# A change to a kernel

A Trainium2 kernel in Tile for eight cores. Each change is traced through the code before it is run; then its result is given, and at the end why.

## The inputs

From the reference program:

~~~python
kernel_name = 'mk_adaln_d1_jaxref_r4_f0587b'
~~~

The reference program's inputs, by name, type and shape, before any split over the cores:

~~~text
L0_attn_x: bfloat16 [4, 2048, 256]
L0_attn_Wq: bfloat16 [256, 256]
L0_attn_bq: bfloat16 [256]
L0_attn_Wk: bfloat16 [256, 256]
L0_attn_bk: bfloat16 [256]
L0_attn_Wv: bfloat16 [256, 256]
L0_attn_bv: bfloat16 [256]
L0_attn_Wo: bfloat16 [256, 256]
L0_attn_bo: bfloat16 [256]
L0_attn_rel_key: bfloat16 [512, 16]
L0_ffn_gate_w: bfloat16 [8, 256]
L0_ffn_gate_b: bfloat16 [8]
L0_ffn_w1: bfloat16 [8, 256, 256]
L0_ffn_b1: bfloat16 [8, 256]
L0_ffn_w2: bfloat16 [8, 256, 256]
L0_ffn_b2: bfloat16 [8, 256]
L0_ffn_w3: bfloat16 [8, 256, 256]
L0_ffn_b3: bfloat16 [8, 256]
L0_c: bfloat16 [4, 256]
L0_wmod: bfloat16 [256, 1536]
~~~

## The kernel

This version passes the check below. Lines that stand in the diff are not repeated here, as marked.

~~~python
from collections import deque
import concourse.bass as bass
import concourse.tile as tile
from concourse import mybir
AF = mybir.ActivationFunctionType
ALU = mybir.AluOpType
BF = mybir.dt.bfloat16
F32 = mybir.dt.float32
U32 = mybir.dt.uint32
I32 = mybir.dt.int32
PSUM = bass.MemoryType.PSUM
NT = 8
EPS = 1e-5
BIG = 3.0e38
def input_shard_spec():
    b = ("core_a", "core_b")
    return {"L0_attn_x": (b, None, None), "L0_c": (b, None)}
def bc(ap, axis, n):
    a = ap.unsqueeze(axis)
    shape = list(a.shape)
    shape[axis] = n
    return a.to_broadcast(shape)
def kernel(tc, ins, outs):
    nc = tc.nc
    V, S, G, PE = nc.vector, nc.scalar, nc.gpsimd, nc.tensor
    x = ins["L0_attn_x"]
    out = outs[0]
    rho_sp = nc.sync.partition_id() % 2
    rho_pool = nc.gpsimd.partition_id() % 2
    rho_dve = nc.vector.partition_id() % 2
    from contextlib import ExitStack
    with ExitStack() as es:
# ... lines 33 to 39 stand in the diff
            return psM.tile(shape, dt, name=name, tag="m")
        ev = [nc.dram_tensor(f"ev{t}", [128, 8, 256], BF) for t in range(NT)]
        cwd = [nc.dram_tensor(f"cwd{t}", [8, 128], BF) for t in range(NT)]
        es.enter_context(tc.manual_schedule(engines={PE.engine, S.engine, V.engine, G.engine}))
        xn = {}
        def load_x(t):
            a = wk.tile([128, 2, 256], BF, name="xn", tag="xn", bufs=3)
            nc.sync.dma_start(out=a[:], in_=x[0, 256 * t:256 * t + 256, :].rearrange("(b p) f -> p b f", p=128))
            xn[t] = a
        def load(nm, shape, src, pl=cst, eng=nc.sync, **kw):
            a = pl.tile(shape, BF, name=nm, **kw)
            eng.dma_start(out=a[:], in_=src)
            return a
# ... lines 53 to 66 stand in the diff
        stk = cst.tile([NB, 128], BF, name="stk")
        nc.sync.dma_start(out=stk[0:16, :], in_=ins["L0_ffn_b1"][:, :].rearrange("e (k p) -> (e k) p", p=128))
# ... lines 69 to 75 stand in the diff
        nc.sync.dma_start(
            out=xo[:].unsqueeze(2),
            in_=x[0].rearrange("(t n two) f -> n t two f", two=2, t=NT)[:, :, bass.ds(rho_sp, 1), :])
        load_x(2)
        gw = load("gw", [8, 256], ins["L0_ffn_gate_w"][:, :])
        gb8 = load("gb8", [128, 8], ins["L0_ffn_gate_b"][None, :].to_broadcast([128, 8]))
        W = {}
        for i in (1, 2, 3):
            W[i] = cst.tile([128, 8, 2, 256], BF, name=f"w{i}")
            for e in range(0, 8, 2):
                nc.sync.dma_start(out=W[i][:, e:e + 2],
                                  in_=ins[f"L0_ffn_w{i}"][e:e + 2].rearrange("e (k p) o -> p e k o", p=128))
        b3 = load("b3", [8, 256], ins["L0_ffn_b3"][:, :])
        def wmod(k, lo, n):
            assert lo % 512 + n <= 512
            return wmc[lo // 512][:, k, lo % 512:lo % 512 + n]
        idf = cst.tile([128, 128], F32, name="idf")
        V.memset(idf[:], 1.0)
        G.affine_select(out=idf[:], in_=idf[:], pattern=[[-1, 128]], compare_op=ALU.is_equal, fill=0.0,
                        base=0, channel_multiplier=1)
        idb = cst.tile([128, 128], BF, name="idb")
# ... lines 97 to 104 stand in the diff
        V.tensor_scalar(i2[:], ii[:], 4, 1, ALU.logical_shift_right, ALU.bitwise_and)
        par = cst.tile([128, 2], F32, name="par")
        for c in range(2):
            V.tensor_scalar(par[:, c:c + 1], i2[:], c, None, ALU.is_equal)
# ... lines 109 to 118 stand in the diff
            G.affine_select(out=W0[:], in_=W0[:], pattern=[[1, 130]], compare_op=ALU.is_ge, fill=0.0,
                            base=0, channel_multiplier=-1)
            G.tensor_copy(msk[:], W0[:, bass.ds(rho_pool, 64, 2)])
            for b0, b1 in ((0, 2), (2, 16)):
                G.memset(Vh[:, b0:b1, :, 16:17], 1.0)
                G.memset(Vh[:, b0:b1, 16, 0:16], 0.0)
            G.iota(iota8[:], pattern=[[1, 8]], base=0, channel_multiplier=0, allow_small_or_imprecise_dtypes=True)
        msk = cst.tile([128, 64], BF, name="msk")
        Kt = cst.tile([128, 2, 2048], BF, name="Kt")
        Vt = cst.tile([128, 16, 17 * 17], BF, name="Vt")
        Vh = Vt[:].rearrange("p b (h d) -> p b h d", d=17)
# ... lines 130 to 138 stand in the diff
                    PE.matmul(p[:, m:m + 1], wmod(k, lo + 128 * m, 128), silb[:, k:k + 1],
                              start=(k == 0), stop=(k == 1))
        def ln(srcs, dst, t0=False):
            nb = len(srcs)
            mv = wk.tile([128, nb, 2], F32, name="mv", tag="mv", bufs=3)
            for b in range(nb):
                st = wk.tile([128, 6], F32, name="st", tag="st", bufs=4)
                V.bn_stats(st[:], srcs[b])
                V.bn_aggr(mv[:, b, :], st[:])
            ve = wk.tile([128, nb], F32, name="ve", tag="ve", bufs=3)
            rs = wk.tile([128, nb], F32, name="rs", tag="rs", bufs=3)
            G.tensor_scalar(ve[:], mv[:, :, 1], EPS, None, ALU.add)
            G.tensor_tensor(rs[:], ve[:], mhalf[:, 0:nb], ALU.pow)
            def fin():
# ... lines 153 to 164 stand in the diff
            def a():
                if t + 2 < NT and t > 0:
                    load_x(t + 2)
                xh = wk.tile([128, 2, 256], BF, name="xh", tag="xh")
                st["fin"] = ln([xn[t][:, b, :] for b in range(2)], [xh[:, b, :] for b in range(2)])
                st["xh"] = xh
            def a2():
                st["fin"]()
            def b():
                xh = st["xh"]
                p = ps([128, 2, 2, 128], BF, name="pxT")
                for k in range(2):
                    for b in range(2):
                        PE.transpose(p[:, k, b, :], xh[:, b, 128 * k:128 * k + 128], idb[:])
                hT = wk.tile([128, 2, 256], BF, name="hT", tag="hT")
                for k in range(2):
                    src = p[:, k].rearrange("p b n -> p (b n)")
                    if first and k == 1:
                        S.activation(hT[:, k, :], src, AF.Identity, bias=mA[:, k:k + 1], scale=mA[:, 2 + k:3 + k])
                    else:
                        V.tensor_scalar(hT[:, k, :], src, mA[:, 2 + k:3 + k], mA[:, k:k + 1], ALU.mult, ALU.add)
                hq = wk.tile([128, 2, 128], BF, name="hq", tag="hq")
                V.tensor_copy(hq[:], hT[:, :, bass.ds(rho_dve, 128, 2)])
                st["hT"], st["hq"] = hT, hq
            def kk():
                hT = st["hT"]
                p = ps([128, 2, 256], name="pK")
                for j in range(2):
                    for k in range(2):
                        PE.matmul(p[:, j, :], Wk[:, k, 128 * j:128 * j + 128], hT[:, k, :],
                                  start=(k == 0), stop=(k == 1))
                if first:
                    S.copy(Kt[:, :, 256 * t:256 * t + 256], p[:])
                else:
# ... lines 199 to 218 stand in the diff
                for b in range(2):
                    for k in range(2):
# ... lines 221 to 262 stand in the diff
                def g():
# ... lines 264 to 282 stand in the diff
                p = ps([128, NB], BF, name="pst")
                PE.transpose(p[:], stk[:], idb[0:NB, 0:NB])
                bT = cst.tile([128, NB], BF, name="bT")
                V.tensor_copy(bT[:], p[:])
                D["bT"] = bT
                p = ps([128, 4], name="pmB")
                modmm(p, 768, 4)
                mB = cst.tile([128, 4], F32, name="mB")
                V.tensor_copy(mB[:, 0:2], p[:, 0:2])
                V.tensor_scalar(mB[:, 2:4], p[:, 2:4], 1.0, None, ALU.add)
                D["mB"] = mB
            def gate(nm, lo):
                def f():
                    p = ps([128, 256], name="pg")
                    for k in range(2):
                        PE.matmul(p[:], silb[:, k:k + 1].to_broadcast([128, 128]), wmod(k, lo, 256),
                                  start=(k == 0), stop=(k == 1))
                    s = wk.tile([128, 256], F32, name="gs", tag="gs", bufs=1)
                    V.tensor_scalar(s[:], p[:], 0.0, None, ALU.is_ge)
                    g = cst.tile([128, 256], F32, name=nm)
                    V.scalar_tensor_tensor(g[:], p[:], 0.25, s[:], ALU.max, ALU.mult)
                    V.tensor_scalar(s[:], p[:], 0.0, None, ALU.is_lt)
                    a = wk.tile([128, 256], F32, name="gabs", tag="gabs", bufs=1)
                    V.scalar_tensor_tensor(a[:], p[:], -0.25, s[:], ALU.min, ALU.mult)
                    G.tensor_tensor(g[:], g[:], a[:], ALU.add)
                    D[nm] = g
                return f
            def b():
                bT = D["bT"]
                p = ps([128, 256], name="pbo")
                for k in range(2):
                    PE.matmul(p[:], bT[:, 32 + k:33 + k].to_broadcast([128, 128]), Wo[:, k, :],
                              start=(k == 0), stop=(k == 1))
                s = wk.tile([128, 256], F32, name="bos", tag="gs", bufs=1)
                V.tensor_tensor(s[:], p[:], bo[:], ALU.add)
                D["gbo"] = cst.tile([128, 256], F32, name="gbo")
                V.tensor_tensor(D["gbo"][:], s[:], D["ga"][:], ALU.mult)
                p = ps([128, 2, 8], BF, name="pgw")
                for k in range(2):
                    PE.transpose(p[:, k, :], gw[:, 128 * k:128 * k + 128], idb[0:8, 0:8])
                D["gwT"] = cst.tile([128, 2, 8], F32, name="gwT")
                V.tensor_copy(D["gwT"][:], p[:])
            return [(a, .6), (gate("ga", 512), .3), (b, .4), (gate("gb", 1280), .3)]
        def late_moe():
            def a():
                bT = D["bT"]
                nb1 = cst.tile([128, 8, 2], BF, name="nb1")
                V.tensor_scalar(nb1[:].rearrange("p e k -> p (e k)"), bT[:, 0:16], -1.0, None, ALU.mult)
                D["nb1"] = nb1
                p = ps([128, 8, 2], name="pb2")
                for e in range(8):
                    for m in range(2):
                        for k in range(2):
                            PE.matmul(p[:, e, m:m + 1], W[2][:, e, k, 128 * m:128 * m + 128],
                                      bT[:, 2 * e + k:2 * e + k + 1], start=(k == 0), stop=(k == 1))
                b2p = cst.tile([128, 8, 2], F32, name="b2p")
                V.tensor_tensor(b2p[:].rearrange("p e m -> p (e m)"), p[:].rearrange("p e m -> p (e m)"),
                                bT[:, 16:32], ALU.add)
                nb2 = cst.tile([128, 8, 2], F32, name="nb2")
                V.tensor_scalar(nb2[:], b2p[:], -1.0, None, ALU.mult)
                D["nb2"] = nb2
                ZB = cst.tile([128, 8, 2, 8], BF, name="ZB")
                G.memset(ZB[:], 0.0)
                for e in range(8):
                    G.tensor_copy(ZB[:, e, :, e], b2p[:, e, :])
                D["ZB"] = ZB
            def b():
                p = ps([8, 256], name="pb3")
                for e in range(8):
                    for k in range(2):
                        PE.matmul(p[:], D["ZB"][:, e, k, :], W[3][:, e, k, :],
                                  start=(e == 0 and k == 0), stop=(e == 7 and k == 1))
                b3p = cst.tile([8, 256], BF, name="b3p")
                V.tensor_tensor(b3p[:], p[:], b3[:], ALU.add)
                D["b3p"] = b3p
            return [(a, 1.8), (b, 1.7)]
        X2, H2, CWB, CWT = {}, {}, {}, {}
        def post_tasks(t):
            st = {}
            def a():
                p = ps([128, 2, 2, 4, 32], BF, name="pOt")
                for m in range(4):
                    PE.transpose(p[:, m // 2, m % 2].rearrange("p r c -> p (r c)"), OT[t][:, m, :], idb[:])
                rl = wk.tile([128, 2, 2, 4], F32, name="rl", tag="rl")
                V.reciprocal(rl[:].rearrange("p c j r -> p (c j) r"), p[:, :, :, :, 16].rearrange("p c j r -> p (c j) r"))
                at = wk.tile([128, 2, 4, 2, 16], BF, name="at", tag="at")
                for j in range(2):
                    V.tensor_tensor(at[:, j].rearrange("p r c d -> p c r d"), p[:, :, j, :, 0:16],
                                    bc(rl[:, :, j], 3, 16), ALU.mult)
                st["at"] = at
                xb = wk.tile([128, 256], F32, name="xb", tag="xb")
                G.tensor_tensor(xb[:], xo[:, t, :], D["gbo"][:], ALU.add)
                st["xb"] = xb
            def b():
                af = st["at"][:].rearrange("p j r c d -> p (j r c d)")
                p = ps([128, 2, 128], BF, name="paT")
                for k in range(2):
                    PE.transpose(p[:, k, :], af[:, 128 * k:128 * k + 128], idb[:])
                aT = wk.tile([128, 2, 128], BF, name="aT", tag="aT")
                V.tensor_copy(aT[:], p[:])
                st["aT"] = aT
            def c():
                p = ps([128, 256], name="pWo")
                for k in range(2):
                    PE.matmul(p[:], st["aT"][:, k, :], Wo[:, k, :], start=(k == 0), stop=(k == 1))
                tmp = wk.tile([128, 256], F32, name="tmp", tag="tmp", bufs=1)
                V.tensor_tensor(tmp[:], p[:], D["ga"][:], ALU.mult)
                X2[t] = wk.tile([128, 256], F32, name="x2", tag="x2", bufs=4)
                V.tensor_tensor(X2[t][:], tmp[:], st["xb"][:], ALU.add)
                xh = wk.tile([128, 256], F32, name="xh2", tag="xh2")
                st["fin"] = ln([X2[t][:]], [xh[:]])
                st["xh"] = xh
            def c2():
                st["fin"]()
            def d():
                p = ps([128, 2, 128], name="ph2")
                for k in range(2):
                    PE.transpose(p[:, k, :], st["xh"][:, 128 * k:128 * k + 128], idf[:])
                h32 = wk.tile([128, 2, 128], F32, name="h32", tag="h32")
# ... lines 402 to 409 stand in the diff
                for k in range(2):
                    PE.matmul(p[:], st["h32"][:, k, :], D["gwT"][:, k, :], start=(k == 0), stop=(k == 1))
                lg = wk.tile([128, 8], F32, name="lg", tag="lg")
                V.tensor_tensor(lg[:], p[:], gb8[:], ALU.add)
                mx = wk.tile([128, 8], F32, name="mx", tag="mx")
                V.max(mx[:], lg[:])
                nm = wk.tile([128, 1], F32, name="nm", tag="nm")
                V.tensor_scalar(nm[:], mx[:, 0:1], -1.0, None, ALU.mult)
                ix = wk.tile([128, 8], U32, name="ix", tag="ix")
                V.max_index(ix[:], mx[:], lg[:])
                ixf = wk.tile([128, 2], F32, name="ixf", tag="ixf")
                V.tensor_copy(ixf[:], ix[:, 0:2])
                ex = wk.tile([128, 8], F32, name="ex", tag="ex")
                sm = wk.tile([128, 1], F32, name="sm", tag="sm")
                S.activation(ex[:], lg[:], AF.Exp, bias=nm[:], accum_out=sm[:])
                st.update(ex=ex, sm=sm, ixf=ixf)
            def e2():
                ex, sm, ixf = st["ex"], st["sm"], st["ixf"]
                rc = wk.tile([128, 1], F32, name="rc", tag="rc")
                V.reciprocal(rc[:], sm[:])
                pr = wk.tile([128, 2], F32, name="pr", tag="pr")
                V.tensor_scalar(pr[:], ex[:, 0:2], rc[:], None, ALU.mult)
                c1 = wk.tile([128, 8], F32, name="c1", tag="c1")
                V.tensor_scalar(c1[:], iota8[:], ixf[:, 0:1], pr[:, 0:1], ALU.is_equal, ALU.mult)
                c2 = wk.tile([128, 8], F32, name="c2", tag="c2")
                V.tensor_scalar(c2[:], iota8[:], ixf[:, 1:2], pr[:, 1:2], ALU.is_equal, ALU.mult)
                cw = wk.tile([128, 8], BF, name="cw", tag="cw")
                V.tensor_tensor(cw[:], c1[:], c2[:], ALU.add)
                st["cw"] = cw
            def f():
                p = ps([8, 128], BF, name="pcw")
# ... lines 441 to 510 stand in the diff
        pr0[1][0]()
        p = ps([128, 4], name="pmA")
# ... lines 513 to 589 stand in the diff
            pv.popleft()[0]()
        while post or moe:
            if post:
                post.popleft()[0]()
            for _ in range(2):
                if moe:
                    moe.popleft()[0]()
        for f, _ in moe_tasks(NT - 1):
            f()
~~~

## The check

Each version is built for the chip and then run in the instruction-level simulator with its race detector on. The run must end, and the outputs must be finite and agree with the reference within bounds. A version can fail by a data race, a semaphore race, a deadlock, NaN or inf, wrong values, a read of memory that it has not written, or a refusal by the build. The simulator fills memory that was never written with NaN and refuses most reads of bytes that still belong to an earlier tile. Tile gives a tile its slot at its first write; tiles of one tag take their slots in the order in which the code first writes them, while other ready work may be reordered; a deadlock over slots is found when the kernel is built.

## Change 1, to the kernel above

~~~diff
--- before.py
+++ after.py
@@ -33,7 +33,8 @@
         pool = lambda name, bufs, **k: es.enter_context(tc.tile_pool(name=name, bufs=bufs, **k))
         cst = pool("cst", 1)
         wk = pool("wk", 2)
-        pp = pool("pp", 38)
+        pn = pool("pn", 2)
+        pf = pool("pf", 24)
         psS = pool("psS", 3, space=PSUM)
         psM = pool("psM", 2, space=PSUM)
         def ps(shape, dt=F32, name="m"):
@@ -53,14 +54,14 @@
         load_x(0)
         cT = load("cT", [128, 2], ins["L0_c"][0, :].rearrange("(k p) -> p k", p=128), eng=nc.scalar)
         wm_src = ins["L0_wmod"][:, :].rearrange("(k p) o -> p k o", p=128)
-        wmc = [load("wmod0", [128, 2, 512], wm_src[:, :, 0:512], pp, nc.scalar, tag="P")]
+        wmc = [load("wmod0", [128, 2, 512], wm_src[:, :, 0:512], pf, nc.scalar, tag="F")]
         rk = ins["L0_attn_rel_key"]
         rkt = load("rkt", [128, 4, 16], rk[:, :].rearrange("(b p) d -> p b d", p=128))
         R0 = load("R0", [128, 16], rk[0:1, :].to_broadcast([128, 16]))
         wsrc = lambda nm: ins["L0_attn_" + nm][:, :].rearrange("(k p) o -> p k o", p=128)
         Wk = load("Wk", [128, 2, 256], wsrc("Wk"))
         Wq = load("Wq", [128, 2, 256], wsrc("Wq"), eng=nc.scalar)
-        bqr = load("bqr", [1, 256], ins["L0_attn_bq"][None, :], eng=nc.scalar)
+        bqT = load("bqT", [128, 2], ins["L0_attn_bq"][:].rearrange("(j p) -> p j", p=128), eng=nc.scalar)
         Wv = load("Wv", [128, 2, 256], wsrc("Wv"))
         load_x(1)
         NB = 34
@@ -69,7 +70,7 @@
         nc.sync.dma_start(out=stk[16:32, :], in_=ins["L0_ffn_b2"][:, :].rearrange("e (k p) -> (e k) p", p=128))
         nc.sync.dma_start(out=stk[32:34, :], in_=ins["L0_attn_bv"][:].rearrange("(k p) -> k p", p=128))
         for i in (1, 2):
-            wmc.append(load(f"wmod{i}", [128, 2, 512], wm_src[:, :, 512 * i:512 * i + 512], pp, tag="P"))
+            wmc.append(load(f"wmod{i}", [128, 2, 512], wm_src[:, :, 512 * i:512 * i + 512], pf, tag="F"))
         Wo = load("Wo", [128, 2, 256], wsrc("Wo"))
         bo = load("bo", [128, 256], ins["L0_attn_bo"][None, :].to_broadcast([128, 256]))
         xo = cst.tile([128, NT, 256], BF, name="xo")
@@ -97,8 +98,6 @@
         G.tensor_copy(idb[:], idf[:])
         mhalf = cst.tile([128, 2], F32, name="mhalf")
         V.memset(mhalf[:], -0.5)
-        one1 = cst.tile([1, 1], BF, name="one1")
-        V.memset(one1[:], 1.0)
         ii = cst.tile([128, 1], I32, name="ii")
         G.iota(ii[:], pattern=[[0, 1]], base=0, channel_multiplier=1)
         i2 = cst.tile([128, 1], I32, name="i2")
@@ -109,10 +108,14 @@
         RTp = cst.tile([128, 832], BF, name="RTp")
         V.memset(RTp[:, 0:160], 0.0)
         V.memset(RTp[:, 672:832], 0.0)
-        psel = cst.tile([128, 2, 256], BF, name="psel")
-        nsel = cst.tile([128, 64, 2], BF, name="nsel")
-        V.tensor_copy(psel[:], bc(par[:], 2, 256))
-        V.tensor_copy(nsel[:], bc(par[:], 1, 64))
+        sel8 = cst.tile([128, 8, 8, 16], BF, name="sel8")
+        G.tensor_copy(sel8[:], bc(idb[:].rearrange("p (i d) -> p i d", d=16), 2, 8))
+        i3 = cst.tile([128, 1], I32, name="i3")
+        V.tensor_scalar(i3[:], ii[:], 4, None, ALU.logical_shift_right)
+        i4 = cst.tile([128, 16, 8], I32, name="i4")
+        G.iota(i4[:], pattern=[[0, 16], [1, 8]], base=0, channel_multiplier=0)
+        mask8 = cst.tile([128, 128], BF, name="mask8")
+        V.tensor_tensor(mask8[:], i3[:].to_broadcast([128, 128]), i4[:].rearrange("p a b -> p (a b)"), ALU.is_equal)
         def late_early():
             W0 = cst.tile([128, 130], F32, name="W0")
             G.memset(W0[:], 1.0)
@@ -130,9 +133,8 @@
         iota8 = cst.tile([128, 8], F32, name="iota8")
         silb = cst.tile([128, 2], BF, name="silb")
         mA = cst.tile([128, 4], F32, name="mA")
-        bqT = cst.tile([128, 4], F32, name="bqT")
         T = cst.tile([128, 768], BF, name="T")
-        QZ, B2 = {}, {}
+        QZ, B8 = {}, {}
         def modmm(p, lo, n):
             for m in range(n):
                 for k in range(2):
@@ -153,12 +155,6 @@
                 for b in range(nb):
                     V.tensor_scalar(dst[b], srcs[b], mv[:, b, 0:1], rs[:, b:b + 1], ALU.subtract, ALU.mult)
             return fin
-        Wqd = cst.tile([128, 2, 2, 8, 2, 16], BF, name="Wqd")
-        wqd = lambda k, m: Wqd[:, k].rearrange("p c a w d -> p (c a w d)")[:, 128 * m:128 * m + 128]
-        bqd = cst.tile([1, 2, 8, 2, 16], BF, name="bqd")
-        def dup(dst, src, eng):
-            for w in range(2):
-                eng(dst[:, :, :, w, :], src.rearrange("p (a c d) -> p c a d", c=2, d=16))
         def proj_tasks(t):
             st = {}
             first = t == 0
@@ -199,20 +195,27 @@
                     V.tensor_copy(Kt[:, :, 256 * t:256 * t + 256], p[:])
             def q():
                 hq = st["hq"]
-                p = ps([128, 2, 2, 128], name="pQ")
-                for m in range(4):
+                p = ps([128, 2, 128], name="pQ")
+                for j in range(2):
                     for k in range(2):
-                        PE.matmul(p[:, m // 2, m % 2, :], wqd(k, m), hq[:, k, :], start=(k == 0), stop=(k == 1))
-                Q = wk.tile([128, 2, 2, 128], BF, name="Q", tag="Q", bufs=1)
-                V.tensor_tensor(Q[:].rearrange("p c j n -> p (c j) n"), p[:].rearrange("p c j n -> p (c j) n"),
-                                bc(bqT[:], 2, 128), ALU.add)
+                        PE.matmul(p[:, j, :], Wq[:, k, 128 * j:128 * j + 128], hq[:, k, :], start=(k == 0), stop=(k == 1))
+                Q = wk.tile([128, 2, 128], BF, name="Q", tag="Q")
+                V.tensor_tensor(Q[:], p[:], bc(bqT[:], 2, 128), ALU.add)
+                st["Q"] = Q
                 QZ[t] = wk.tile([128, 2, 2, 128], BF, name="QZ", tag="QZ")
-                B2[t] = wk.tile([128, 2, 2, 128], BF, name="B2", tag="B2")
-                E = V
-                E.tensor_tensor(QZ[t][:].rearrange("p c j n -> p c (j n)"), Q[:].rearrange("p c j n -> p c (j n)"),
-                                psel[:], ALU.mult)
-                E.tensor_tensor(B2[t][:].rearrange("p c j n -> p (c j) n"), Q[:].rearrange("p c j n -> p (c j) n"),
-                                bc(nsel[:].rearrange("p a b -> p (a b)"), 1, 4), ALU.mult)
+                for c in range(2):
+                    V.tensor_scalar(QZ[t][:, c], Q[:], par[:, c:c + 1], None, ALU.mult)
+            def s8(r):
+                def f():
+                    if r == 0:
+                        B8[t] = wk.tile([128, 4, 2, 2, 128], BF, name="B8", tag="B8")
+                    p = ps([128, 2, 256], name="pS8")
+                    for c in range(2):
+                        PE.matmul(p[:, c, :], sel8[:, 2 * r + c].rearrange("p a d -> p (a d)"),
+                                  st["Q"][:].rearrange("p j n -> p (j n)"), start=True, stop=True)
+                    V.tensor_tensor(B8[t][:, r].rearrange("p c j n -> p (c j) n"),
+                                    p[:].rearrange("p c (j n) -> p (c j) n", j=2), bc(mask8[:], 1, 4), ALU.mult)
+                return f
             def v():
                 hT = st["hT"]
                 p = ps([128, 2, 256], name="pV")
@@ -221,42 +224,60 @@
                         PE.matmul(p[:, b, :], hT[:, k, 128 * b:128 * b + 128], Wv[:, k, :],
                                   start=(k == 0), stop=(k == 1))
                 V.tensor_copy(Vh[:, 2 * t:2 * t + 2, 0:16, 0:16], p[:].rearrange("p b (h d) -> p b h d", h=16))
-            return [(a, 0.0), (a2, 0.0), (b, 0.3), (kk, .45), (q, .45), (v, .45)]
-        P = {}
-        def scores(t, d):
-            us = [0, 1] if d <= 2 * t else [1]
-            near = d <= 4
-            s = [psS.tile([128, 2, 4, 2, 64], F32, name="s", tag="s") for _ in range(2)]
+            return [(a, 0.0), (a2, 0.0), (b, 0.3), (q, .25)], [(kk, .45), (s8(0), .23), (s8(1), .23), (v, .45), (s8(2), .23), (s8(3), .23)]
+        PN, PF = {}, {}
+        def steps(t):
+            nn = min(5, 2 * t + 1)
+            out = [("far", kb) for kb in range(2 * t - 4)]
+            out.append(("half", nn))
+            return out + [("near", d) for d in range(nn - 1, -1, -1)]
+        def scores(t, kind, i):
+            s = [psS.tile([128, 2, 4, 128], F32, name="s", tag="s") for _ in range(2)]
+            if kind == "far":
+                ops = [(i, slice(0, 128), slice(0, 128))]
+            else:
+                ops = [(2 * t + u - i, slice(64 * u, 64 * u + 64), slice(64 - 64 * u, 128 - 64 * u))
+                       for u in ([1] if kind == "half" else [1, 0])]
+            bias = kind == "near" or (kind == "half" and i <= 4)
             for j in range(2):
-                for u in us:
-                    kb = 2 * t + u - d
+                for kb, qs, os in ops:
                     for r in range(4):
-                        PE.matmul(s[r // 2][:, r % 2].rearrange("p (c j) u n -> p c j u n", c=2)[:, :, j, u, :],
+                        PE.matmul(s[r // 2][:, r % 2].rearrange("p (c j) n -> p c j n", c=2)[:, :, j, os],
                                   Kt[32 * r:32 * r + 32, j, 128 * kb:128 * kb + 128],
-                                  QZ[t][32 * r:32 * r + 32, :, j, 64 * u:64 * u + 64],
-                                  start=(j == 0 and u == us[0]), stop=not near, tile_position=(32 * r, 0),
+                                  QZ[t][32 * r:32 * r + 32, :, j, qs],
+                                  start=(j == 0 and kb == ops[0][0]), stop=not bias, tile_position=(32 * r, 0),
                                   skip_group_check=True)
-            if near:
-                u0 = us[0]
-                for a in range(32):
-                    w0 = 640 - 4 * a - 128 * d
+            if bias:
+                for a in range(8):
+                    w0 = 640 - 16 * a - 128 * i
                     for r in range(4):
-                        PE.matmul(s[r // 2][:, r % 2, :, u0:, 2 * a:2 * a + 2],
-                                  T[32 * r:32 * r + 32, w0:w0 + 128],
-                                  B2[t][32 * r:32 * r + 32].rearrange("p c j (u n) -> p (c j) u n", u=2)[:, :, u0:, 2 * a:2 * a + 2],
-                                  start=False, stop=True, tile_position=(32 * r, 0), skip_group_check=True)
-            P[t, d] = []
+                        o = s[r // 2][:, r % 2].rearrange("p m (u n) -> p m u n", u=2)
+                        b = B8[t][:, r].rearrange("p c j (u n) -> p (c j) u n", u=2)
+                        for u in ([1] if kind == "half" else [None]):
+                            if u is None:
+                                PE.matmul(o[:, :, :, 8 * a:8 * a + 8], T[:, w0:w0 + 128], b[:, :, ::-1, 8 * a:8 * a + 8],
+                                          start=False, stop=True, skip_group_check=True)
+                            else:
+                                PE.matmul(o[:, :, 0, 8 * a:8 * a + 8], T[:, w0:w0 + 128], b[:, :, 1, 8 * a:8 * a + 8],
+                                          start=False, stop=True, skip_group_check=True)
             for X in range(2):
-                pt = pp.tile([128, 2, 4, 2, 64], BF, name="P", tag="P")
-                if us[0] == 0:
-                    S.activation(pt[:].rearrange("p r j u n -> p (r j u n)"),
-                                 s[X][:].rearrange("p r j u n -> p (r j u n)"), AF.Exp, scale=0.25)
+                if kind == "far":
+                    pt = pf.tile([128, 8, 128], BF, name="F", tag="F")
+                    PF.setdefault((t, i), []).append(pt)
+                    S.activation(pt[:].rearrange("p a n -> p (a n)"), s[X][:].rearrange("p r m n -> p (r m n)"),
+                                 AF.Exp, scale=0.25)
+                    continue
+                if (t, X) not in PN:
+                    PN[t, X] = pn.tile([128, 8, 6 * 128], BF, name="N", tag="N")
+                dst = PN[t, X]
+                src = s[X][:].rearrange("p r m n -> p (r m) n")
+                if kind == "half":
+                    S.activation(dst[:, :, 128 * i + 64:128 * i + 128], src[:, :, 0:64], AF.Exp, scale=0.25)
                 else:
-                    S.activation(pt[:, :, :, 1, :], s[X][:, :, :, 1, :], AF.Exp, scale=0.25)
-                if d == 0:
-                    v = pt[:].rearrange("p r j u n -> p (r j u) n")
-                    V.tensor_tensor(v, v, bc(msk[:], 1, 16), ALU.mult)
-                P[t, d].append(pt)
+                    S.activation(dst[:, :, 128 * i + 64:128 * i + 192], src, AF.Exp, scale=0.25)
+                    if i == 0:
+                        v = dst[:, :, 64:192].rearrange("p a (u n) -> p a u n", u=2)
+                        V.tensor_tensor(v, v, bc(bc(msk[:], 1, 2), 1, 8), ALU.mult)
         OT = {}
         def pv_tasks(t):
             def f(m):
@@ -264,19 +285,24 @@
                     c, j = m // 2, m % 2
                     if m == 0:
                         OT[t] = wk.tile([128, 4, 128], BF, name="OT", tag="OT")
-                    o = ps([128, 2, 64], name="pO")
-                    for d in range(2 * t + 2):
-                        for u in ([0, 1] if d <= 2 * t else [1]):
-                            kb = 2 * t + u - d
-                            for r in range(4):
-                                h = 8 * j + 2 * r + c
-                                PE.matmul(o[32 * r:32 * r + 32, u, :], Vt[:, kb, 17 * h:17 * h + 32],
-                                          P[t, d][r // 2][:, r % 2, m, u, :],
-                                          start=(d == 0 and u == 0), stop=(kb == 0), tile_position=(0, 32 * r),
-                                          skip_group_check=True)
-                    V.tensor_copy(OT[t][:, m, :], o[:].rearrange("p u n -> p (u n)"))
+                    o = ps([128, 128], name="pO")
+                    top = 2 * t + 1
+                    for kb in range(top + 1):
+                        far = kb < 2 * t - 4
+                        qs = slice(64, 128) if kb == top else slice(0, 128)
+                        for r in range(4):
+                            h = 8 * j + 2 * r + c
+                            if far:
+                                mov = PF[t, kb][r // 2][:, 4 * (r % 2) + m, :]
+                            else:
+                                sl = top - kb
+                                mov = PN[t, r // 2][:, 4 * (r % 2) + m, 128 * sl + qs.start:128 * sl + 128]
+                            PE.matmul(o[32 * r:32 * r + 32, qs], Vt[:, kb, 17 * h:17 * h + 32], mov,
+                                      start=(kb == 0), stop=(kb >= top - 1), tile_position=(0, 32 * r),
+                                      skip_group_check=True)
+                    V.tensor_copy(OT[t][:, m, :], o[:])
                 return g
-            return [(f(m), .2 + .065 * (2 * t + 1.5)) for m in range(4)]
+            return [(f(m), .2 + .06 * (2 * t + 2)) for m in range(4)]
         D = {}
         def late_consts():
             def a():
@@ -402,8 +428,10 @@
                 for k in range(2):
                     V.tensor_scalar(h32[:, k, :], p[:, k, :], D["mB"][:, 2 + k:3 + k], D["mB"][:, k:k + 1],
                                     ALU.mult, ALU.add)
-                H2[t] = wk.tile([128, 2, 128], BF, name="h2T", tag="h2T", bufs=4)
-                V.tensor_copy(H2[t][:], h32[:])
+                g0, n, _ = grp[t]
+                if t == g0:
+                    H2[g0] = wk.tile([128, 2, 256], BF, name="h2T", tag="h2T", bufs=3)
+                G.tensor_copy(H2[g0][:, :, 128 * (t - g0):128 * (t - g0) + 128], h32[:])
                 st["h32"] = h32
             def e():
                 p = ps([128, 8], name="pgate")
@@ -441,70 +469,90 @@
                 PE.transpose(p[:], st["cw"][:], idb[:])
                 CWT[t] = wk.tile([8, 128], BF, name="cwT", tag="cwT", bufs=4)
                 V.tensor_copy(CWT[t][:], p[:])
-                CWB[t] = wk.tile([128, 8, 128], BF, name="cwb", tag="cwb", bufs=4)
+                g0, n, _ = grp[t]
+                if t == g0:
+                    CWB[g0] = wk.tile([128, 8, 256], BF, name="cwb", tag="cwb", bufs=2)
                 nc.sync.dma_start(out=cwd[t][:, :], in_=CWT[t][:])
-                nc.sync.dma_start(out=CWB[t][:], in_=cwd[t][:, :].unsqueeze(0).to_broadcast([128, 8, 128]))
+                nc.sync.dma_start(out=CWB[g0][:, :, 128 * (t - g0):128 * (t - g0) + 128],
+                                  in_=cwd[t][:, :].unsqueeze(0).to_broadcast([128, 8, 128]))
             return [(a, .4), (b, .2), (c, .3), (c2, 0.), (d, .5), (e, .2), (e2, 0.), (f, .1)]
-        def moe_tasks(t):
+        grp = {}
+        for g0, n in ((0, 2), (2, 2), (4, 2), (6, 1), (7, 1)):
+            for t in range(g0, g0 + n):
+                grp[t] = (g0, n, 2 // n)
+        def moe_tasks(t0):
+            _, n, ne = grp[t0]
+            nt = 128 * n
             h1, h2 = {}, {}
-            def l1(e2):
+            def layer(i, e0, src):
+                p = ps([128, ne, 2, nt], name=f"pl{i}")
+                for ee in range(ne):
+                    for m in range(2):
+                        for k in range(2):
+                            PE.matmul(p[:, ee, m, :], W[i][:, e0 + ee, k, 128 * m:128 * m + 128], src(ee, k),
+                                      start=(k == 0), stop=(k == 1))
+                return p[:].rearrange("p e m n -> p (e m) n")
+            def relu(dst, p, nb, e0):
+                V.tensor_tensor(dst[:].rearrange("p e m n -> p (e m) n"), p,
+                                bc(nb[:, e0:e0 + ne, :].rearrange("p e m -> p (e m)"), 2, nt), ALU.max)
+            def l1(e0):
                 def f():
-                    p = ps([128, 2, 2, 128], name="pl1")
-                    for ee in range(2):
-                        for m in range(2):
-                            for k in range(2):
-                                PE.matmul(p[:, ee, m, :], W[1][:, 2 * e2 + ee, k, 128 * m:128 * m + 128],
-                                          H2[t][:, k, :], start=(k == 0), stop=(k == 1))
-                    h1[e2] = wk.tile([128, 2, 2, 128], BF, name="h1", tag="h1", bufs=4)
-                    V.tensor_tensor(h1[e2][:].rearrange("p e m n -> p (e m) n"),
-                                    p[:].rearrange("p e m n -> p (e m) n"),
-                                    bc(D["nb1"][:, 2 * e2:2 * e2 + 2, :].rearrange("p e m -> p (e m)"), 2, 128), ALU.max)
+                    p = layer(1, e0, lambda ee, k: H2[t0][:, k, 0:nt])
+                    h1[e0] = wk.tile([128, ne, 2, nt], BF, name="h1", tag="h1", bufs=4)
+                    relu(h1[e0], p, D["nb1"], e0)
                 return f
-            def l2(e2):
+            def l2(e0):
                 def f():
-                    p = ps([128, 2, 2, 128], name="pl2")
-                    for ee in range(2):
-                        for m in range(2):
-                            for k in range(2):
-                                PE.matmul(p[:, ee, m, :], W[2][:, 2 * e2 + ee, k, 128 * m:128 * m + 128],
-                                          h1[e2][:, ee, k, :], start=(k == 0), stop=(k == 1))
-                    hh = wk.tile([128, 2, 2, 128], BF, name="hh", tag="hh", bufs=2)
-                    V.tensor_tensor(hh[:].rearrange("p e m n -> p (e m) n"),
-                                    p[:].rearrange("p e m n -> p (e m) n"),
-                                    bc(D["nb2"][:, 2 * e2:2 * e2 + 2, :].rearrange("p e m -> p (e m)"), 2, 128), ALU.max)
-                    h2[e2] = wk.tile([128, 2, 2, 128], BF, name="h2", tag="h2", bufs=6)
-                    G.tensor_tensor(h2[e2][:], hh[:], bc(CWB[t][:, 2 * e2:2 * e2 + 2, :], 2, 2), ALU.mult)
+                    p = layer(2, e0, lambda ee, k: h1[e0][:, ee, k, :])
+                    hh = wk.tile([128, ne, 2, nt], BF, name="hh", tag="hh", bufs=2)
+                    relu(hh, p, D["nb2"], e0)
+                    h2[e0] = wk.tile([128, ne, 2, nt], BF, name="h2", tag="h2", bufs=9)
+                    G.tensor_tensor(h2[e0][:], hh[:], bc(CWB[t0][:, e0:e0 + ne, 0:nt], 2, 2), ALU.mult)
                 return f
             st = {}
-            def l3():
-                p = ps([128, 256], name="pl3")
-                for e in range(8):
-                    for k in range(2):
-                        PE.matmul(p[:], h2[e // 2][:, e % 2, k, :], W[3][:, e, k, :],
-                                  start=(e == 0 and k == 0), stop=False)
-                PE.matmul(p[:], CWT[t][:], D["b3p"][:], start=False, stop=True)
-                y = wk.tile([128, 256], F32, name="y", tag="y", bufs=1)
-                V.tensor_tensor(y[:], p[:], D["gb"][:], ALU.mult)
-                mine = wk.tile([128, 256], BF, name="mine", tag="mine")
-                V.tensor_tensor(mine[:], y[:], X2[t][:], ALU.add)
-                st["mine"] = mine
-            def send():
-                inc = cc.remote_dma_broadcast_einops(ev[t][:, :, :], st["mine"][:], remote_sem=cc.sems[t],
-                                                     repeat="R p f -> p R f" if False else "R p f -> S p R f")
-                cc.wait_inc(cc.sems[t], inc, acquire=[ev[t][:, :, :]])
-                nc.sync.dma_start(
-                    out=out[:, 256 * t:256 * t + 256, :].rearrange("b (p r) f -> p b r f", r=2),
-                    in_=ev[t][:, :, :].rearrange("p (b r) f -> p b r f", r=2))
+            def l3(t, part):
+                ts = slice(128 * (t - t0), 128 * (t - t0) + 128)
+                def f():
+                    if part == 0:
+                        st[t] = ps([128, 256], name="pl3")
+                    p = st[t]
+                    for e in range(4 * part, 4 * part + 4):
+                        for k in range(2):
+                            PE.matmul(p[:], h2[e // ne * ne][:, e % ne, k, ts], W[3][:, e, k, :],
+                                      start=(e == 0 and k == 0), stop=False)
+                    if part == 0:
+                        return
+                    PE.matmul(p[:], CWT[t][:], D["b3p"][:], start=False, stop=True)
+                    y = wk.tile([128, 256], F32, name="y", tag="y", bufs=1)
+                    V.tensor_tensor(y[:], p[:], D["gb"][:], ALU.mult)
+                    mine = wk.tile([128, 256], BF, name="mine", tag="mine")
+                    V.tensor_tensor(mine[:], y[:], X2[t][:], ALU.add)
+                    st["mine", t] = mine
+                return f
+            def send(t):
+                def f():
+                    inc = cc.remote_dma_broadcast_einops(ev[t][:, :, :], st["mine", t][:], remote_sem=cc.sems[t],
+                                                         repeat="R p f -> S p R f")
+                    cc.wait_inc(cc.sems[t], inc, acquire=[ev[t][:, :, :]])
+                    nc.sync.dma_start(
+                        out=out[:, 256 * t:256 * t + 256, :].rearrange("b (p r) f -> p b r f", r=2),
+                        in_=ev[t][:, :, :].rearrange("p (b r) f -> p b r f", r=2))
+                return f
             C = .46
-            return [(l1(0), C), (l1(1), C), (l1(2), C), (l2(0), C), (l1(3), C), (l2(1), C), (l2(2), C), (l2(3), C),
-                    (l3, 1.8), (send, 0.)]
+            E = list(range(0, 8, ne))
+            q = [(l1(E[0]), C), (l1(E[1]), C)]
+            for i in range(2, len(E)):
+                q += [(l1(E[i]), C), (l2(E[i - 2]), C)]
+            q += [(l2(E[-2]), C), (l2(E[-1]), C)]
+            for t in range(t0, t0 + n):
+                q += [(l3(t, 0), .9), (l3(t, 1), .95), (send(t), 0.)]
+            return q
         th = cst.tile([128, 2], F32, name="th")
         S.activation(th[:], cT[:], AF.Tanh, scale=0.5)
-        for k in range(2):
-            dup(Wqd[:, k], Wq[:, k, :], S.copy)
-        dup(bqd[:], bqr[:], G.tensor_copy)
         sil = cst.tile([128, 2], F32, name="sil")
         pr0, pr1 = proj_tasks(0), proj_tasks(1)
+        pr0, qr0 = pr0
+        pr1, qr1 = pr1
         pr0[0][0]()
         V.tensor_scalar(sil[:], th[:], 1.0, 0.5, ALU.add, ALU.mult)
         V.tensor_tensor(silb[:], sil[:], cT[:], ALU.mult)
@@ -513,77 +561,89 @@
         modmm(p, 0, 4)
         V.tensor_copy(mA[:, 0:2], p[:, 0:2])
         V.tensor_scalar(mA[:, 2:4], p[:, 2:4], 1.0, None, ALU.add)
-        NTd = pp.tile([128, 4, 8, 16], BF, name="NTd", tag="P")
+        NTd = wk.tile([128, 4, 8, 16], BF, name="NTd", tag="NTd", bufs=1)
         V.tensor_tensor(NTd[:], bc(rkt[:], 2, 8), bc(bc(R0[:], 1, 8), 1, 4), ALU.subtract)
-        pr0[2][0]()
         p = ps([128, 4, 128], BF, name="pT")
         for b in range(4):
             PE.transpose(p[:, b, :], NTd[:, b].rearrange("p a d -> p (a d)"), idb[:])
         S.copy(RTp[:, 160:672], p[:].rearrange("p b n -> p (b n)"))
+        for c in range(8):
+            nc.sync.dma_start(out=T[16 * c:16 * c + 16, :],
+                              in_=RTp[16 * c:16 * c + 16, bass.ds(31 - 2 * c - rho_sp, 768)])
+        pr0[2][0]()
         pr0[3][0]()
-        p = ps([128, 4], name="pbq")
-        for m in range(4):
-            PE.matmul(p[:, m:m + 1], bqd[:].rearrange("p c a w d -> p (c a w d)")[:, 128 * m:128 * m + 128], one1[:],
-                      start=True, stop=True)
-        V.tensor_copy(bqT[:], p[:])
-        pr0[4][0]()
-        Tm = pp.tile([128, 768], BF, name="Tm", tag="P")
-        V.tensor_scalar(Tm[:], RTp[:, bass.ds(31 - rho_dve, 768)], par[:, 0:1], None, ALU.mult)
-        V.scalar_tensor_tensor(T[:], RTp[:, bass.ds(29 - rho_dve, 768)], par[:, 1:2], Tm[:], ALU.mult, ALU.add)
+        qr0[0][0]()
+        for i in (1, 2, 4, 5):
+            qr0[i][0]()
         pr1[0][0]()
         late_early()
         cc = es.enter_context(tc.collective(replica_groups=[list(range(8))], shared_outs=[ev[t][:, :, :] for t in range(NT)], sems=NT))
-        moe, pv, post, proj, late = deque(), deque(), deque(), deque(), deque()
-        proj.append(pr0[5])
+        moe, pv, post, proj, proj2, late = deque(), deque(), deque(), deque(), deque(), deque()
+        proj2.append(qr0[3])
         proj.extend(pr1[1:])
-        SLOT = 1.95
+        pend2 = qr1
+        SLOT = 2.0
         for t in range(NT):
-            n = 2 * t + 2
+            todo = steps(t)
+            nfar = max(0, 2 * t - 4)
             if t > 0:
                 pv.extend(pv_tasks(t - 1))
                 post.extend(post_tasks(t - 1))
+                if t > 1:
+                    proj2.extend(pend2)
+                    pend2 = []
                 if t + 1 < NT:
-                    proj.extend(proj_tasks(t + 1))
+                    a, b = proj_tasks(t + 1)
+                    proj.extend(a)
+                    if t > 1:
+                        pend2 = b
+                    else:
+                        proj.extend(b)
+            else:
+                proj.extend(pend2)
+                pend2 = []
             if t == 1:
                 late.extend(late_consts())
             if t == 2:
                 late.extend(late_moe())
-            for d in range(n):
-                scores(t, d)
-                left = n - d
-                budget = SLOT - (1.06 if d <= 4 else .33)
-                used = 0.0
-                def run(q):
-                    nonlocal used
-                    f, c = q.popleft()
-                    f()
-                    used += c
+            def run(q):
+                f, c = q.popleft()
+                f()
+                used[0] += c
+            for i, (kind, arg) in enumerate(todo):
+                used = [0.0]
+                if kind != "far":
+                    while pv:
+                        run(pv)
+                if kind == "near" or (kind == "half" and arg <= 4):
+                    while proj2 and t > 0:
+                        run(proj2)
+                scores(t, kind, arg)
+                left = len(todo) - i
+                budget = SLOT - {"far": .35, "half": .35, "near": 1.4}[kind]
+                for _ in range(-(-len(proj2) // max(1, nfar + 1 - i))):
+                    run(proj2)
+                if pv:
+                    run(pv)
+                    while pv and used[0] + pv[0][1] < budget:
+                        run(pv)
                 for _ in range(-(-len(proj) // left)):
                     run(proj)
-                if pv:
-                    run(pv)
-                    while pv and used + pv[0][1] < budget:
-                        run(pv)
-                elif post and not (late and t == 1):
+                if post and not pv and not (late and t == 1):
                     run(post)
                     if len(post) > left:
                         run(post)
                 if late:
                     run(late)
-                while moe and used + .5 * moe[0][1] < budget:
+                while moe and used[0] + .5 * moe[0][1] < budget:
                     run(moe)
-                    if post and not pv and used < budget and len(post) > left:
+                    if post and not pv and used[0] < budget and len(post) > left:
                         run(post)
-            while proj:
-                run(proj)
-            while pv:
-                run(pv)
-            while late:
-                run(late)
-            while post:
-                run(post)
-            if t > 0:
-                moe.extend(moe_tasks(t - 1))
+            for q in (proj, pv, late, post):
+                while q:
+                    run(q)
+            if t > 0 and grp[t - 1][0] + grp[t - 1][1] == t:
+                moe.extend(moe_tasks(grp[t - 1][0]))
         pv.extend(pv_tasks(NT - 1))
         post.extend(post_tasks(NT - 1))
         while pv:
~~~

### Trace

1. Hunks in order.
- Pools: `pp` (38) becomes `pn` (2) and `pf` (24).
- Loads: `wmod*` move to tag F, and `bqT` is loaded transposed.
- Constants: `psel`, `nsel`, `one1` go; `sel8`, `mask8`, `i3`, `i4` come. `Wqd` and `bqd` go.
- proj: `q` uses `Wq` directly, new `s8` builds `B8`, and the return is two lists.
- scores: steps become far, half and near; P goes to `PN` (two tiles per t) and `PF`.
- pv: one group per r over kb.
- post: `H2` and `CWB` (bufs 2) are held per group, while `x2` stays `bufs=4`.
- moe: groups of two t up to t=5, then of one; l3 is split into two parts holding one psM tile.
- Driver: `T` by DMA, `SLOT = 2.0`, new queues and budgets.

2. Does `PN` cover each read? Near i writes columns 128i+64 to 128i+192. Its first half is u=1, kb=2t+1-i, and its second is u=0, kb=2t-i. The reader takes `sl = top - kb`. For t=0, nn=1: half writes 192:256 (kb 0), near 0 writes 64:192. Reads are kb 0 at 128:256 and kb 1 at 64:128, all written. For t=3, slots 0 to 5 hold kb 7 down to 2, and far covers kb 0 and 1. For t=7, far covers 0 to 9. Coverage closes.

3. Can `pn` with two slots stall? Tiles of t are first written in a half step, and `if kind != "far": while pv: run(pv)` emits all readers of t-1 first. Closed for `pn`.

4. Accumulation flags in scores: each r has its own bank (`s[r // 2][:, r % 2]`, 4·128 fp32 = 2 KiB). `start` is true only for j=0 and the first u; later matmuls find clear bits and overwrite, then the bias adds. This is the first idiom that the Trainium skill's PSUM page allows. `psS` takes 3·2 banks and `psM` 2, so 8 in all.

5. Index bounds: `w0 = 640 - 16a - 128i` runs from 640 down to 16, and +128 stays within 768. `bass.ds(31 - 2c - rho, 768)` starts between 16 and 31, within 832. `B8[0]` is complete before scores(0), since indices 1, 2, 4, 5 of `qr0` are the four s8 parts. `B8` for later t is flushed by `while proj2 and t > 0` before a bias step. Closed.

6. Is the tile held across l3 parts a hazard? `st[t] = ps(...)` keeps one of two psM slots while other tasks use the second. That narrows PE's rotation but does not by itself stop it, if the free slot can be reused.

7. The slots first written in post whose release depends on moe progress: `X2[t]` (4), `CWT[t]` (4), `CWB` (2), `H2` (3). V runs under `tc.manual_schedule(engines={...})`. `X2[4]` is the fifth x2 tile, so it needs `X2[0]` released, and the last reader of that is `V.tensor_tensor(mine[:], y[:], X2[t][:], ALU.add)` in l3(0,1). The question is whether l3(0,1) is emitted before post(4)'s `c`, in iteration t=5. The moe queue is not drained at an iteration's end: `for q in (proj, pv, late, post)`. It must be counted.

8. Group (0,1) enters moe at the end of t=2 (`grp[1]` gives 0+2 == 2). Order: 16 layer tasks of .46, then l3(0,0) .9 as number 17 and l3(0,1) .95 as number 18. Budgets: far and half 1.65, near .6; a moe task runs if used + half its cost is below the budget.

9. t=3: 2 far, half, 5 near; pv .56 each; proj2 holds kk .45, s8 .23, s8 .23, v .45, s8 .23, s8 .23.
- far 0: .68 + .56 = 1.24, one moe. far 1: the same, total 2.
- half: two pv 1.12, two s8, b, post a and b: none.
- near 4: q .25, c .3 = .55: none. near 3: c2, one (3). near 2: d .5, none. near 1: e .2, one (4). near 0: e2, one (5).
- f runs in the drain. Five moe tasks done.

10. t=4: 4 far, half, 5 near; pv .68.
- far 0: .68 + .68 = 1.36, one (6). far 1: .23 + two pv = 1.59, none. far 2: v .45, pv, b .3, post a: none. far 3: s8 .23, q .25, post b .2 = .68, two (8).
- half: .23 + c .3 = .53, two (10).
- near 4: c2, one (11). near 3: d, none. near 2: e, one (12). near 1: e2, one (13). near 0: f .1, one (14).
- Fourteen done; group (2,3) is queued behind.

11. t=5: 6 far, half, 5 near; pv .8.
- far 0: .45 + .8 = 1.25, one (15).
- far 1: .23 + .8 = 1.03, one, then 1.49 + .23 is over (16).
- far 2: .23 + .8 + b .3 = 1.33; l3(0,0) needs 1.33 + .45 = 1.78, not below 1.65.
- far 3: v .45 + .8 + q .25 = 1.5; pv is now empty, so post a runs, 1.9.
- far 4: .23 + post b .2 = .43; l3(0,0) runs (17), used 1.33; l3(0,1) needs 1.805: refused.
- far 5: .23, then `run(post)` pops `c` of post(4), ahead of the moe loop.

So `V.tensor_tensor(X2[t][:], tmp[:], st["xb"][:], ALU.add)` for t=4 is emitted while l3(0,1), number 18, is not.

12. What can free a slot? The four slots hold `X2[0]` to `X2[3]`. `X2[0]` is read again by `mine` in l3(0,1); `X2[1]` to `X2[3]` are read later still. That `mine` is a V instruction behind the waiting write on V. If V keeps emission order, V waits on itself. The only escape would be V being reordered past the write, which `manual_schedule` naming `V.engine` speaks against.

13. Was it already so in the kernel above? There l3(0) came from a queue entered one iteration earlier, per t rather than per pair. The grouping delays group (0,1) until after t=2, while `bufs=4` did not change. The late entry is what makes the count short.

14. `CWB[4]` comes in post(4)'s `f`, and needs the l2 tasks of group 0, all within the first 16; those are emitted, so CWB would not stall there. Only x2 stops first.

15. Weighing: coverage, flags and indices close. The slot cycle on x2 depends on build-time arithmetic only, so it is met on every run, and the build meets it before any simulation. A numerical fault elsewhere would come later. The forecast is a deadlock over the x2 slots, expected when the kernel is built.

Verdict before the run: it deadlocks (chance of passing: 9 in 100).

### Result

The version deadlocked.

~~~text
concourse.bass_interp.DeadlockException: Deadlock detected!
Tile x2_3073 (needed by I-3074, InstTensorTensor from kernel.py::417) is waiting for a slot of tag 'x2' (without tag= or offset=, a tile's tag is its name) of pool 'wk' (bufs=4); all of that tag's slots are held by x2_1142, x2_1742, x2_2347, x2_863.
If the tiles on a line above must be live at the same time, raise bufs= for their tag or give some of them another tag.
Core 0, ins I-3078, InstBNStats from kernel.py::148 deadlocked waiting for instruction I-3074, InstTensorTensor from kernel.py::417 to complete in instruction I-3078
Core 0, ins I-3079, InstBNStatsAggregate from kernel.py::149 deadlocked waiting for instruction I-3078, InstBNStats from kernel.py::148 to complete in instruction I-3079
Core 0, ins I-3082, InstTensorScalarPtr from kernel.py::152 deadlocked waiting for instruction I-3079, InstBNStatsAggregate from kernel.py::149 to complete in instruction I-3082
Core 0, ins I-3083, InstTensorTensor from kernel.py::153 deadlocked waiting for instruction I-3082, InstTensorScalarPtr from kernel.py::152 to complete in instruction I-3083
Core 0, ins I-3094, InstTensorTensor from kernel.py::527 deadlocked waiting for instruction I-3079, InstBNStatsAggregate from kernel.py::149 to start in instruction I-3094
Core 0, ins I-3096, InstTensorTensor from kernel.py::529 deadlocked waiting for instruction I-3094, InstTensorTensor from kernel.py::527 to complete in instruction I-3096
Core 0, ins I-3097, InstRemoteDMABroadcastHostgenTriggerAnt from kernel.py::534 deadlocked waiting for instruction I-3096, InstTensorTensor from kernel.py::529 to complete in instruction I-3097
Core 0, ins I-3097, InstRemoteDMABroadcastHostgenTriggerAnt from kernel.py::534 deadlocked waiting for instruction I-3083, InstTensorTensor from kernel.py::153 to start in instruction I-3097
[cut]
~~~

## Trying a fix

Steps 11 and 12 found this fault: x2_3073 is `X2[4]`, first written by I-3074 at line 417, while four tiles hold tag x2. I-3094 and I-3096, lines 527 and 529, belong to l3(0,1), emitted behind it. A fifth slot bridges that gap.

~~~diff
--- before.py
+++ after.py
@@ -414,5 +414,5 @@
                 tmp = wk.tile([128, 256], F32, name="tmp", tag="tmp", bufs=1)
                 V.tensor_tensor(tmp[:], p[:], D["ga"][:], ALU.mult)
-                X2[t] = wk.tile([128, 256], F32, name="x2", tag="x2", bufs=4)
+                X2[t] = wk.tile([128, 256], F32, name="x2", tag="x2", bufs=5)
                 V.tensor_tensor(X2[t][:], tmp[:], st["xb"][:], ALU.add)
                 xh = wk.tile([128, 256], F32, name="xh2", tag="xh2")
~~~

`X2[4]` takes the fifth slot, so V reaches l3(0,1). Counted on, l3(1,1) is emitted in the next half step, before `X2[5]`, so five suffice; `CWT[4]` comes after l3(0,1), and cwb, h2T, h2 and F stay within their slots. The slot adds 1 KiB per partition to roughly 202 of 208. The main remaining risk is a fault that the deadlock hid, in values or in the race check. Chance of passing: 83 in 100.

The patched version passed the check.

The run confirms that five x2 slots are enough, with `cwT` left at four, and that no second fault was hidden behind the wait for the check; the patched version was not run on a chip. The patch cures the fault for the check, adds no ordering and keeps the pairs, the split l3 and the budgets. It gives up 1 KiB per partition, and no other printed tag needed mending. The forecast's total of roughly 202 KiB stays an estimate.

## Why change 1 failed

The deciding rule, from the check's terms and the message's line that `y` waits for the `bn_aggr` to start: a tile takes a slot at its first write, and V keeps emission order, so where both are on V, the last read that frees a slot has to be emitted before the write that needs it. Before the change, `moe.extend(moe_tasks(t - 1))` queued t=0 one iteration earlier, with its l3 ninth, and four slots were enough.

On a chip. The build stops while the instructions are being ordered, so no program exists and nothing reaches a chip.

The trace in hindsight. Step 11 decided it, with steps 7 and 12, and the counts of 5, 14 and 17 finished moe tasks hold. Step 11 has one false figure: after task 16 in far 1 the next task is `l3(0, 0)`, refused at 1.49 + .45 = 1.94, not a layer task at 1.49 + .23; the count does not change. Step 5 names the wrong line for `B8` of later t: the s8 tasks of t=1 and t=2 go through `proj`, which is drained at the end of an iteration, and from t=3 on the split by `max(1, nfar + 1 - i)` has emptied `proj2` by the end of the half step, before the first near step, so `while proj2 and t > 0` finds nothing left; its conclusion holds. Step 12 left V's order partly to inference from `manual_schedule`, which the message settles. Step 14 looked at `CWB` but left `CWT` uncounted: `CWT[4]` is first written in `f`, emitted in near 1 of t=5, after `l3(0, 1)` in far 5, so its four slots are enough. That steps 2 to 5 close agrees with the patched version, which passes with only the x2 count changed.

To carry over. When work is batched so that a tile's last reader moves to a later queue entry, count by hand the tasks emitted before the first write that needs the slot back, and compare with `bufs` for every tag held until that reader.
